# Post-attention projection and expert stage: both layer norms split into two token halves, expert loop reordered by half, expert output moved to other PSUM banks

A Trainium2 kernel in raw Bass, reviewed for correctness before it was run.

## The reference

~~~python
import numpy as np
import jax
import jax.numpy as jnp
def _softmax(x, axis=-1):
    return jax.nn.softmax(x, axis=axis)
def _gelu(x):
    return jax.nn.gelu(x, approximate=True)
def _silu(x):
    return jax.nn.silu(x)
def _sigmoid(x):
    return jax.nn.sigmoid(x)
def _layernorm(x, axis=-1, eps=1e-05):
    m = jnp.mean(x, axis=axis, keepdims=True)
    v = jnp.var(x, axis=axis, keepdims=True)
    return (x - m) / jnp.sqrt(v + eps)
def _scatter_add(tgt, idx, src, axis=0):
    return tgt.at[idx].add(src)
def _segment_sum(src, seg, n):
    return jax.ops.segment_sum(src, seg, n)
kernel_name = 'mk_decoder_postln_d1_seqx_r8_240588'
def setup_inputs(seed: int=0):
    np.random.seed(seed)
    _w = jnp.asarray
    def _rec_inputs():
        import jax
        import jax.numpy as jnp
        _rk = jax.random.key(seed)
        x = -0.000125 + 0.9999 * jax.random.normal(jax.random.fold_in(_rk, 1), (4, 256, 256), jnp.float32)
        _lenS = 256 - jax.random.randint(jax.random.fold_in(_rk, 7), (4,), 0, max(1, 256 // 4) + 1, jnp.int32)
        _lenS2 = 256 - jax.random.randint(jax.random.fold_in(_rk, 8), (4,), 0, max(1, 256 // 4) + 1, jnp.int32)
        itok_BxS_13_99985 = jax.random.randint(jax.random.fold_in(_rk, 11), (4, 256), 13, 99986, jnp.int32)
        _ctx_2048P = jax.random.normal(jax.random.fold_in(_rk, 12), (4, 16, 256), jnp.float32)
        _ctx_2048c = jax.random.dirichlet(jax.random.fold_in(_rk, 512), 0.3 * jnp.ones((16,), jnp.float32), (4, 256))
        _ctx_2048t = jnp.einsum('bsk,bkd->bsd', _ctx_2048c, _ctx_2048P)
        _ctx_2048t = _ctx_2048t * jax.lax.rsqrt(jnp.mean(jnp.square(_ctx_2048t)) + 1e-12) * 0.953939
        ctx_2048 = 6.82029e-06 + 0.0200006 * (_ctx_2048t + 0.3 * jax.random.normal(jax.random.fold_in(_rk, 612), (4, 256, 256), jnp.float32))
        return (x, itok_BxS_13_99985, ctx_2048)
    x, itok_BxS_13_99985, ctx_2048 = _rec_inputs()
    def _L0_attn_setup():
        import jax, jax.numpy as jnp
        import numpy as np
        HIDDEN = 256
        HEADS = 16
        HEAD_DIM = HIDDEN // HEADS
        SCALE = 1.0 / np.sqrt(HEAD_DIM).astype(np.float32)
        key = jax.random.key(seed)
        k1, k2, k3, k4, k5 = jax.random.split(key, 5)
        B, QL = (8, 128)
        NB, BS = (32, 128)
        query = jax.random.normal(k1, (B, QL, HIDDEN), dtype=jnp.float32)
        kv_k = jax.random.normal(k2, (NB, BS, HIDDEN), dtype=jnp.float32)
        kv_v = jax.random.normal(k3, (NB, BS, HIDDEN), dtype=jnp.float32)
        Wq = jax.random.normal(k4, (HIDDEN, HIDDEN), dtype=jnp.float32) * (1.0 / np.sqrt(HIDDEN))
        Wo = jax.random.normal(k5, (HIDDEN, HIDDEN), dtype=jnp.float32) * (1.0 / np.sqrt(HIDDEN))
        return {'query': query, 'kv_k': kv_k, 'kv_v': kv_v, 'Wq': Wq, 'Wo': Wo}
    _L0_attn_all = _L0_attn_setup()
    _L0_attn_in = {k: v for k, v in _L0_attn_all.items() if k in ('kv_k', 'kv_v', 'Wq', 'Wo')}
    del _L0_attn_all
    def _L0_xattn_setup():
        import jax, jax.numpy as jnp
        import numpy as np
        B, S, D = (4, 512, 256)
        E = 4
        F = 1024 // E
        VOCAB = 12500
        key = jax.random.key(seed)
        k1, k2, k3, k4, k5 = jax.random.split(key, 5)
        hidden_states = jax.random.normal(k1, (B, S, D), dtype=jnp.float32)
        token_ids = jax.random.randint(k2, (B, S), 0, VOCAB, dtype=jnp.int64)
        Wg = jax.random.normal(k3, (E, F, D), dtype=jnp.float32) * 0.02
        Wu = jax.random.normal(k4, (E, F, D), dtype=jnp.float32) * 0.02
        Wd = jax.random.normal(k5, (E, D, F), dtype=jnp.float32) * 0.02
        return {'hidden_states': hidden_states, 'token_ids': token_ids, 'Wg': Wg, 'Wu': Wu, 'Wd': Wd}
    _L0_xattn_all = _L0_xattn_setup()
    _L0_xattn_in = {k: v for k, v in _L0_xattn_all.items() if k in ()}
    del _L0_xattn_all
    def _L0_ffn_setup():
        import jax, jax.numpy as jnp
        import numpy as np
        HIDDEN = 256
        FFN = 176
        N_EXPERTS = 64
        TOP_K = 6
        N_SHARED = 2
        SHARED_FFN = FFN * N_SHARED
        ROUTED_SCALING = 1.0
        EPS = 1e-20
        def _moe_forward(x, gate_w, w_gate_up, w_down, ws_gate_up, ws_down):
            T = x.shape[0]
            logits = jnp.einsum('th,eh->te', x.astype(jnp.float32), gate_w.astype(jnp.float32))
            scores = jax.nn.softmax(logits, axis=-1)
            topk_w, topk_ids = jax.lax.top_k(scores, TOP_K)
            topk_w = topk_w / (jnp.sum(topk_w, axis=-1, keepdims=True) + EPS)
            topk_w = topk_w * ROUTED_SCALING
            comb = jnp.zeros((T, N_EXPERTS), dtype=x.dtype)
            comb = comb.at[jnp.arange(T)[:, None], topk_ids].add(topk_w.astype(x.dtype))
            gu = jnp.einsum('th,efh->tef', x, w_gate_up)
            g, u = (gu[..., :FFN], gu[..., FFN:])
            act = jax.nn.silu(g) * u
            act = act * comb[:, :, None]
            routed = jnp.einsum('tef,ehf->th', act, w_down)
            sgu = jnp.einsum('th,fh->tf', x, ws_gate_up)
            sg, su = (sgu[..., :SHARED_FFN], sgu[..., SHARED_FFN:])
            shared = jnp.einsum('tf,hf->th', jax.nn.silu(sg) * su, ws_down)
            return routed + shared
        key = jax.random.key(seed)
        k0, k1, k2, k3, k4, k5 = jax.random.split(key, 6)
        hidden_states = jax.random.normal(k0, (1, 32, HIDDEN), dtype=jnp.float32)
        gate_w = jax.random.normal(k1, (N_EXPERTS, HIDDEN), dtype=jnp.float32) * 0.05
        w_gate_up = jax.random.normal(k2, (N_EXPERTS, 2 * FFN, HIDDEN), dtype=jnp.float32) * 0.02
        w_down = jax.random.normal(k3, (N_EXPERTS, HIDDEN, FFN), dtype=jnp.float32) * 0.02
        ws_gate_up = jax.random.normal(k4, (2 * SHARED_FFN, HIDDEN), dtype=jnp.float32) * 0.02
        ws_down = jax.random.normal(k5, (HIDDEN, SHARED_FFN), dtype=jnp.float32) * 0.02
        return {'hidden_states': hidden_states, 'gate_w': gate_w, 'w_gate_up': w_gate_up, 'w_down': w_down, 'ws_gate_up': ws_gate_up, 'ws_down': ws_down}
    _L0_ffn_all = _L0_ffn_setup()
    _L0_ffn_in = {k: v for k, v in _L0_ffn_all.items() if k in ('gate_w', 'w_gate_up', 'w_down', 'ws_gate_up', 'ws_down')}
    del _L0_ffn_all
    return {'x': x, 'itok_BxS_13_99985': itok_BxS_13_99985, 'ctx_2048': ctx_2048, 'L0_attn_kv_k': _L0_attn_in['kv_k'], 'L0_attn_kv_v': _L0_attn_in['kv_v'], 'L0_attn_Wq': _L0_attn_in['Wq'], 'L0_attn_Wo': _L0_attn_in['Wo'], 'L0_ffn_gate_w': _L0_ffn_in['gate_w'], 'L0_ffn_w_gate_up': _L0_ffn_in['w_gate_up'], 'L0_ffn_w_down': _L0_ffn_in['w_down'], 'L0_ffn_ws_gate_up': _L0_ffn_in['ws_gate_up'], 'L0_ffn_ws_down': _L0_ffn_in['ws_down']}
def reference(x, itok_BxS_13_99985, ctx_2048, L0_attn_kv_k, L0_attn_kv_v, L0_attn_Wq, L0_attn_Wo, L0_ffn_gate_w, L0_ffn_w_gate_up, L0_ffn_w_down, L0_ffn_ws_gate_up, L0_ffn_ws_down):
    import jax
    import jax.numpy as jnp
    def _L0_attn_ref(query, kv_k, kv_v, Wq, Wo):
        import jax, jax.numpy as jnp
        import numpy as np
        HIDDEN = 256
        HEADS = 16
        HEAD_DIM = HIDDEN // HEADS
        SCALE = 1.0 / np.sqrt(HEAD_DIM).astype(np.float32)
        B, QL, _ = query.shape
        NB, BS, _ = kv_k.shape
        KV = NB * BS
        Q = (query @ Wq.T).reshape(B, QL, HEADS, HEAD_DIM)
        K = kv_k.reshape(KV, HEADS, HEAD_DIM)
        V = kv_v.reshape(KV, HEADS, HEAD_DIM)
        scores = jnp.einsum('bqhd,khd->bhqk', Q, K) * SCALE
        attn = jax.nn.softmax(scores, axis=-1)
        out = jnp.einsum('bhqk,khd->bqhd', attn, V).reshape(B, QL, HIDDEN)
        return out @ Wo.T
    def _L0_xattn_ref(hidden_states, token_ids, Wg, Wu, Wd):
        import jax, jax.numpy as jnp
        import numpy as np
        B, S, D = (4, 512, 256)
        E = 4
        F = 1024 // E
        VOCAB = 12500
        tokens_per_expert = VOCAB // E
        tid = jnp.clip(token_ids, 0, VOCAB - 1)
        expert_ids = jnp.minimum(tid // tokens_per_expert, E - 1)
        out = jnp.zeros_like(hidden_states)
        for e in range(E):
            g = jax.nn.silu(jnp.einsum('bsd,fd->bsf', hidden_states, Wg[e]))
            u = jnp.einsum('bsd,fd->bsf', hidden_states, Wu[e])
            y = jnp.einsum('bsf,df->bsd', g * u, Wd[e])
            out = jnp.where((expert_ids == e)[..., None], y, out)
        return out
    def _L0_ffn_ref(hidden_states, gate_w, w_gate_up, w_down, ws_gate_up, ws_down):
        import jax, jax.numpy as jnp
        import numpy as np
        HIDDEN = 256
        FFN = 176
        N_EXPERTS = 64
        TOP_K = 6
        N_SHARED = 2
        SHARED_FFN = FFN * N_SHARED
        ROUTED_SCALING = 1.0
        EPS = 1e-20
        def _moe_forward(x, gate_w, w_gate_up, w_down, ws_gate_up, ws_down):
            T = x.shape[0]
            logits = jnp.einsum('th,eh->te', x.astype(jnp.float32), gate_w.astype(jnp.float32))
            scores = jax.nn.softmax(logits, axis=-1)
            topk_w, topk_ids = jax.lax.top_k(scores, TOP_K)
            topk_w = topk_w / (jnp.sum(topk_w, axis=-1, keepdims=True) + EPS)
            topk_w = topk_w * ROUTED_SCALING
            comb = jnp.zeros((T, N_EXPERTS), dtype=x.dtype)
            comb = comb.at[jnp.arange(T)[:, None], topk_ids].add(topk_w.astype(x.dtype))
            gu = jnp.einsum('th,efh->tef', x, w_gate_up)
            g, u = (gu[..., :FFN], gu[..., FFN:])
            act = jax.nn.silu(g) * u
            act = act * comb[:, :, None]
            routed = jnp.einsum('tef,ehf->th', act, w_down)
            sgu = jnp.einsum('th,fh->tf', x, ws_gate_up)
            sg, su = (sgu[..., :SHARED_FFN], sgu[..., SHARED_FFN:])
            shared = jnp.einsum('tf,hf->th', jax.nn.silu(sg) * su, ws_down)
            return routed + shared
        B, S, H = hidden_states.shape
        x = hidden_states.reshape(-1, H)
        out = _moe_forward(x, gate_w, w_gate_up, w_down, ws_gate_up, ws_down)
        return out.reshape(B, S, H)
    x = _layernorm(x + _L0_attn_ref(x, L0_attn_kv_k, L0_attn_kv_v, L0_attn_Wq, L0_attn_Wo), axis=-1)
    x = _layernorm(x + _L0_xattn_ref(x, itok_BxS_13_99985, ctx_2048, ctx_2048, ctx_2048), axis=-1)
    x = _layernorm(x + _L0_ffn_ref(x, L0_ffn_gate_w, L0_ffn_w_gate_up, L0_ffn_w_down, L0_ffn_ws_gate_up, L0_ffn_ws_down), axis=-1)
    return x
_drawn_inputs = setup_inputs
def setup_inputs(seed=0):
    import zlib
    import numpy as np
    out = dict(_drawn_inputs(seed))
    spreads = {}
    factors = {'L0_ffn_gate_w': 8.0,
     'L0_ffn_w_gate_up': 8.0,
     'L0_ffn_w_down': 8.0,
     'L0_ffn_ws_gate_up': 2.846,
     'L0_ffn_ws_down': 2.839}
    for name, (base, spread) in spreads.items():
        noise = np.random.default_rng([zlib.crc32(name.encode()), seed]).standard_normal(out[name].shape)
        drawn = base * np.exp(spread * noise) if base else spread * noise
        out[name] = jnp.asarray(drawn.astype(out[name].dtype))
    for name, factor in factors.items():
        out[name] = (out[name] * factor).astype(out[name].dtype)
    return out
~~~

## The kernel before

This version passed the check below.

Parts that the change does not touch are left out, as marked.

~~~python
import numpy as np
import concourse.bass as bass
from concourse import mybir
from contextlib import ExitStack
F32 = mybir.dt.float32
BF16 = mybir.dt.bfloat16
I32 = mybir.dt.int32
U32 = mybir.dt.uint32
ALU = mybir.AluOpType
ACT = mybir.ActivationFunctionType
AX = mybir.AxisListType
P = 128
T, D = 1024, 256
DC = D // P
QT = T // P
HEADS, HD = 16, 16
KV = 4096
KT = KV // P
SCALE = 1.0 / 4.0
EPS = 1e-5
GROUPS = [(0, 0), (0, 1), (0, 2), (1, 0), (1, 1), (2, 0)]
RUNS = [(0, 3), (1, 2), (2, 1)]
ROWS = len(GROUPS) * HD
MROWS = 3
RING = 4
AHEAD = 3
HALF = 512
PAIRS = QT * KV // 1024
FIRST_PAIRS = 6
STEPS = 2 * KT
ROWS_AT = (STEPS - 4, STEPS - 1)
STARTED = 3
SLOTS = 4
SG = STEPS // 4
CHS = [1024, 512]
E1 = 4
F1 = 256
VOCAB = 12500
def attention(nc, ctx, a, oT, keep):
    sb = lambda name, shape, dt: ctx.enter_context(nc.sbuf_tensor(name, shape, dt))
    pb = lambda name, shape: ctx.enter_context(nc.psum_tensor(name, shape, F32))
    sem = lambda name: ctx.enter_context(nc.semaphore(name))
# ... lines 43 to 82 left out
    kparts = nc.dram_tensor("kparts", [3, D, KV], BF16, kind="Internal").ap()
    qparts = nc.dram_tensor("qparts", [3, D, T], BF16, kind="Internal").ap()
# ... lines 85 to 113 left out
    LOADED = 2 * len(RUNS) * 16
    NCHS = [KV // ch for ch in CHS]
    UNITS = [("k", 0), ("k", 1), ("q", 0), ("q", 1)] + [("k", i) for i in range(2, NCHS[0])] + [("q", 2), ("q", 3)]
# ... lines 117 to 121 left out
    TURNS = [(0, 0)] + [turn for u in range(len(UNITS)) for turn in ((u + 1, 0), (u, 1)) if turn[0] < len(UNITS)]
    nth_turn = {turn: n + 1 for n, turn in enumerate(TURNS)}
    RING_OF = [(kind, k) for n in range(STEPS)
               for kind, k in [("row", half) for half in range(2) if ROWS_AT[half] == n] + [("block", n)]]
    def bank(kind, k):
        return RING_OF.index((kind, k)) % 3
    LAST_BANKS = [Sb[:, n, :] for n in range(3)] + [Mb[:, n // 2, n % 2 * HALF:(n % 2 + 1) * HALF] for n in range(4)]
# ... lines 129 to 231 left out
    def _(pool):
        order = [0]
        def link(ins):
            order[0] += 1
            ins.then_inc(s_kpo, 1)
            pool.wait_ge(s_kpo, order[0])
        def select(m, compare, base=0, pattern=None, fill=1.0):
            link(nc.gpsimd.affine_select(out=m, in_=m, compare_op=compare, fill=fill, base=base,
                                         pattern=pattern or [[-1, m.shape[1]]], channel_multiplier=1))
# ... lines 241 to 257 left out
        pool.wait_ge(s_zero, 1)
        def pad_v(h, b, nth, waits):
            pool.wait_ge(s_vload[b], 16 * nth)
            if waits:
                pool.wait_ge(s_pv, SLOTS + (h - 1) * SG)
                pool.wait_ge(s_v, h)
            nc.gpsimd.tensor_tensor(vpad[b][:, :, 0:HD], vstage[b][:, :, :],
                                    zero[:, :].rearrange("p (k d) -> p k d", k=KT), ALU.add).then_inc(s_v, 1)
        pad_v(0, 0, 1, False)
        pool.wait_ge(s_v, 1)
# ... lines 268 to 282 left out
        for i in range(NCHS[1]):
# ... lines 284 to 289 left out
            link(nc.gpsimd.tensor_copy(part[:, 1, :], res[:, :]))
            nc.gpsimd.tensor_tensor(part[:, 2, :], res[:, :], part[:, 1, :], ALU.subtract).then_inc(s_kp, 1)
            pool.wait_ge(s_kp, i + 1)
        for h in range(2, RING):
# ... lines 294 to 298 left out
    def _(act):
# ... lines 300 to 312 left out
        def move_rows(h, b, half):
            act.wait_ge(s_mt, 2 * h + half + 1)
            nc.scalar.activation(qstack[b][ROWS:ROWS + MROWS, half * HALF:(half + 1) * HALF],
                                 Sb[ROWS:ROWS + MROWS, bank("row", half), :], ACT.Copy).then_inc(s_qm, 1)
        def exps(h, first, end, last=False):
            for n in range(first, end):
# ... lines 319 to 350 left out
    def _(dve):
        nc.vector.memset(zero[:, :], 0.0).then_inc(s_zero, 1)
        for u, second in TURNS:
            src, res, part = unit(u)
            if second:
                dve.wait_ge(s_hm, nth_turn[u, 1])
                dve.wait_ge(s_rl, nth_turn[u, 0])
                nc.vector.tensor_tensor(part[2], res[:, :], part[1], ALU.subtract).then_inc(s_rl, 1)
            else:
                dve.wait_ge(s_hm, nth_turn[u, 0])
                if u >= 2:
                    dve.wait_ge(s_rl, nth_turn[u - 2, 1])
                nc.vector.tensor_tensor(res[:, :], src[:, :], part[0], ALU.subtract).then_inc(s_rl, 1)
        def link(ins, count):
            ins.then_inc(s_mch, 1)
            dve.wait_ge(s_mch, count)
        CHAIN = 3
# ... lines 368 to 377 left out
        def low_part(h):
            dve.wait_ge(s_mid, h + 1)
            nc.vector.tensor_tensor(m3[:, :, 2], mres2[:, :], m3[:, :, 1], ALU.subtract).then_inc(s_m3, 1)
        def maxima(h, first, chain):
            for j in range(PAIRS):
# ... lines 383 to 402 left out
    def _(pe):
# ... lines 404 to 421 left out
        def max_rows(h, half):
            for qt in range(4):
                last = nc.tensor.matmul(Sb[ROWS:ROWS + MROWS, bank("row", half), qt * P:(qt + 1) * P], m3[:, 4 * half + qt, :],
                                        ident[:, :], start=True, stop=True)
            last.then_inc(s_mt, 1)
        def weigh(h, b, g):
# ... lines 428 to 433 left out
            for c in range(4):
                last = nc.tensor.matmul(Ob[32 * c:32 * c + 32, :], vpad[b % 2][:, 4 * s + c, :],
                                        weights[:, g % SLOTS, c, :], start=(s == 0), stop=(s == SG // 2 - 1),
                                        skip_group_check=True)
            last.then_inc(s_pv, 1)
        def steps(h, b, nth, left, first, end):
            for n in range(first, end):
                half, kt = n // KT, n % KT
# ... lines 442 to 454 left out
                elif n == 1:
                    pe.wait_ge(s_qm, 2)
                nc.tensor.matmul(block_bank(n, left < 1), kstack[b][:, kt * P:(kt + 1) * P],
                                 qstack[b][:, half * HALF:(half + 1) * HALF], start=True, stop=True
                                 ).then_inc(s_st, 1)
                j = n // 2 + FIRST_PAIRS
                if j < PAIRS and left >= 1:
                    pair(h + 1, (b + 1) % RING, j, n % 2, False)
                elif left >= 2:
                    if j == PAIRS and n % 2 == 0:
                        stacked(b + 2, nth)
                    pair(h + 2, (b + 2) % RING, j - PAIRS, n % 2, False)
                if left >= 1 and n >= 5 and n % 4 == 1:
                    weigh(h, b, n // 4 - 1)
                if left < 1 and n >= 8 and n % 4 == 0:
                    weigh(h, b, n // 4 - 2)
        def stacked(b, nth):
            pe.wait_ge(s_stack[b % RING], LOADED * (nth + b // RING - (b % RING == 0)))
        def head(h, b, nth, left):
            steps(h, b, nth, left, STARTED, STEPS)
            if left >= 1:
                b1, nth1 = (b + 1) % RING, nth + (b + 1) // RING
                steps(h + 1, b1, nth1, left - 1, 0, STARTED - 1)
                weigh(h, b, SG - 1)
# ... lines 479 to 483 left out
        for j in range(PAIRS):
            for u in range(2):
                pair(0, 0, j, u, True)
        pe.wait_ge(s_rl, len(TURNS))
        pe.wait_ge(s_const, 1)
# ... lines 489 to 502 left out
            head(h, h % RING, h // RING + 1, min(2, HEADS - 1 - h))
def project_and_experts(nc, ctx, oT, keep):
    sb = lambda name, shape, dt: ctx.enter_context(nc.sbuf_tensor(name, shape, dt))
    sem = lambda name: ctx.enter_context(nc.semaphore(name))
    banks = [ctx.enter_context(nc.psum_tensor(f"bank{i}", [P, 2, HALF], F32)) for i in range(4)]
    x, woT, ctxT, mask, ident = (keep[n] for n in ("x", "woT", "ctxT", "mask", "ident"))
    den = sb("den", [P, 4, P], F32)
    rden = sb("rden", [P, P], F32)
    rres = sb("rres", [P, P], F32)
    rpart = sb("rpart", [P, 3, P], BF16)
    rrow = sb("rrow", [3 * HEADS, T], BF16)
    att = sb("att", [P, DC, T], F32)
    stats = sb("stats", [P, QT, 6], F32)
    mv = sb("mv", [P, QT, 2], F32)
    var = sb("var", [P, QT], F32)
    std = sb("std", [P, QT], F32)
    rstd = sb("rstd", [P, QT], F32)
    x1 = sb("x1", [P, QT, D], F32)
    x1T = sb("x1T", [P, DC, T], F32)
    silu = sb("silu", [P, 2, HALF], F32)
    hid = oT[:, 0:E1 * 2, :].rearrange("p (e f) t -> p e f t", f=2)
    xm = oT[:, E1 * 2:E1 * 4, :].rearrange("p (e c) t -> p e c t", c=DC)
    s_den = sem("s_den")
    s_rden = sem("s_rden")
    s_rrow = sem("s_rrow")
    s_u = sem("s_u")
    s_uc = sem("s_uc")
    s_r = sem("s_r")
    s_dch = sem("s_dch")
    s_att = sem("s_att")
    s_proj = sem("s_proj")
    s_sum = sem("s_sum")
    s_var = sem("s_var")
    s_std = sem("s_std")
    s_x1 = sem("s_x1")
    s_tr = sem("s_tr")
    s_x1T = sem("s_x1T")
    s_xm = [sem("s_xmd"), sem("s_xmp")]
    s_z = sem("s_z")
    s_si = sem("s_si")
    s_h = sem("s_h")
    s_y = sem("s_y")
    s_x2 = sem("s_x2")
    block = ctx.enter_context(nc.Block())
    SPREAD = T // P
    def order_of_z():
        for e in range(E1):
            for half in range(2):
                for f in range(2):
                    yield e, half, f
    @block.sync
    def _(sp):
        for g in range(4):
            sp.dma_start(den[:, g, :], oT[32 * g + HD:32 * g + HD + 1, :, :]).then_inc(s_den, 16)
        sp.wait_ge(s_rden, 1)
        for part in range(3):
            sp.dma_start(rrow[part * HEADS:(part + 1) * HEADS, :].rearrange("h (c t) -> h c t", c=SPREAD),
                         rpart[:, part, :]).then_inc(s_rrow, 16)
    @block.gpsimd
    def _(pool):
        for qt in range(QT):
            pool.wait_ge(s_x1T, qt + 1)
            t = slice(qt * P, (qt + 1) * P)
            for e in (2, 3):
                m = mask[:, e, t].rearrange("p (o t) -> p o t", o=1).broadcast_to([P, DC, P])
                nc.gpsimd.tensor_tensor(xm[:, e, :, t], x1T[:, :, t], m, ALU.mult).then_inc(s_xm[1], 1)
                pool.wait_ge(s_xm[1], 2 * qt + e - 1)
    @block.scalar
    def _(act):
        for c in range(DC):
            act.wait_ge(s_u, c + 1)
            nc.scalar.activation(att[:, c, :], banks[c][:, :, :].rearrange("p a n -> p (a n)"), ACT.Copy
                                 ).then_inc(s_uc, 1)
        def root(nth):
            act.wait_ge(s_var, nth)
            nc.scalar.activation(std[:, :], var[:, :], ACT.Sqrt).then_inc(s_std, 1)
        root(1)
        for qt in range(QT):
            act.wait_ge(s_tr, qt + 1)
            nc.scalar.activation(x1T[:, :, qt * P:(qt + 1) * P], banks[2 + qt % 2][:, 0, 0:D]
                                 .rearrange("p (c n) -> p c n", c=DC), ACT.Copy).then_inc(s_x1T, 1)
        for n in range(4 * E1):
            act.wait_ge(s_z, n + 1)
            if n >= 2:
                act.wait_ge(s_h, n - 1)
            nc.scalar.activation(silu[:, n % 2, :], banks[n % 4][:, 0, :], ACT.Silu).then_inc(s_si, 1)
        root(2)
    @block.vector
    def _(dve):
        order = [0]
        def link(ins):
            order[0] += 1
            ins.then_inc(s_dch, 1)
            dve.wait_ge(s_dch, order[0])
        dve.wait_ge(s_den, 64)
        link(nc.vector.tensor_tensor(den[:, 0:2, :], den[:, 0:2, :], den[:, 2:4, :], ALU.add))
        link(nc.vector.tensor_tensor(den[:, 0, :], den[:, 0, :], den[:, 1, :], ALU.add))
        link(nc.vector.reciprocal(rden[:, :], den[:, 0, :]))
        link(nc.vector.tensor_copy(rpart[:, 0, :], rden[:, :]))
        link(nc.vector.tensor_tensor(rres[:, :], rden[:, :], rpart[:, 0, :], ALU.subtract))
        link(nc.vector.tensor_copy(rpart[:, 1, :], rres[:, :]))
        nc.vector.tensor_tensor(rpart[:, 2, :], rres[:, :], rpart[:, 1, :], ALU.subtract).then_inc(s_rden, 1)
        dve.wait_ge(s_uc, DC)
        for n in range(2 * DC):
            half, c = n // DC, n % DC
            t = slice(half * HALF, (half + 1) * HALF)
            dve.wait_ge(s_r, n + 1)
            nc.vector.tensor_tensor(att[:, c, t], banks[2 + c][:, half, :], att[:, c, t], ALU.mult
                                    ).then_inc(s_att, 1)
        def statistics(nth, qt, bank, base):
            nc.vector.tensor_tensor(base, bank, base, ALU.add).then_inc(s_sum, 1)
            dve.wait_ge(s_sum, nth)
            link(nc.vector.bn_stats(stats[:, qt, :], base))
            link(nc.vector.bn_aggr(mv[:, qt, :], stats[:, qt, :]))
        def deviations(nth):
            nc.vector.tensor_scalar(var[:, :], mv[:, :, 1], EPS, None, ALU.add).then_inc(s_var, 1)
            dve.wait_ge(s_std, nth)
            link(nc.vector.reciprocal(rstd[:, :], std[:, :]))
        def normalise(qt, out, base, done):
            nc.vector.tensor_scalar(out, base, mv[:, qt, 0:1], rstd[:, qt:qt + 1], ALU.subtract,
                                    ALU.mult).then_inc(done, 1)
        for qt in range(QT):
            dve.wait_ge(s_proj, qt + 1)
            statistics(qt + 1, qt, banks[qt % 2][:, 0, 0:D], x[:, qt, :])
        deviations(1)
        for qt in range(QT):
            normalise(qt, x1[:, qt, :], x[:, qt, :], s_x1)
        for qt in range(QT):
            dve.wait_ge(s_x1T, qt + 1)
            t = slice(qt * P, (qt + 1) * P)
            for e in (0, 1):
                m = mask[:, e, t].rearrange("p (o t) -> p o t", o=1).broadcast_to([P, DC, P])
                nc.vector.tensor_tensor(xm[:, e, :, t], x1T[:, :, t], m, ALU.mult).then_inc(s_xm[0], 1)
        for n, (e, half, f) in enumerate(order_of_z()):
            dve.wait_ge(s_si, n + 1)
            nc.vector.tensor_tensor(hid[:, e, f, half * HALF:(half + 1) * HALF], banks[n % 4][:, 0, :],
                                    silu[:, n % 2, :], ALU.mult).then_inc(s_h, 1)
        dve.wait_ge(s_x1, QT)
        for qt in range(QT):
            dve.wait_ge(s_y, qt + 1)
            statistics(QT + qt + 1, qt, banks[qt % 2][:, 0, 0:D], x1[:, qt, :])
        deviations(2)
        for qt in range(QT):
            normalise(qt, x[:, qt, :], x1[:, qt, :], s_x2)
    @block.tensor
    def _(pe):
        for c in range(DC):
            for half in range(2):
                for j in range(2):
                    for q in range(4):
                        last = nc.tensor.matmul(banks[c][32 * q:32 * q + 32, half, :], keep["pick"][:, j, :],
                                                oT[:, 8 * c + 2 * q + j, half * HALF:(half + 1) * HALF],
                                                start=(j == 0), stop=(j == 1), skip_group_check=True)
            last.then_inc(s_u, 1)
        pe.wait_ge(s_rrow, 3 * 16)
        for n in range(2 * DC):
            half, c = n // DC, n % DC
            nc.tensor.matmul(banks[2 + c][:, half, :], keep["spread"][:, 8 * c:8 * c + 8, :]
                             .rearrange("h q m -> h (q m)"), rrow[:, half * HALF:(half + 1) * HALF],
                             start=True, stop=True).then_inc(s_r, 1)
        for qt in range(QT):
            if qt % (QT // 2) == 0:
                pe.wait_ge(s_att, DC * (qt // (QT // 2) + 1))
            if qt >= 2:
                pe.wait_ge(s_sum, qt - 1)
            for c in range(DC):
                last = nc.tensor.matmul(banks[qt % 2][:, 0, 0:D], att[:, c, qt * P:(qt + 1) * P], woT[:, c, :],
                                        start=(c == 0), stop=(c == DC - 1))
            last.then_inc(s_proj, 1)
        for qt in range(QT):
            pe.wait_ge(s_x1, qt + 1)
            if qt >= 2:
                pe.wait_ge(s_x1T, qt - 1)
            for c in range(DC):
                last = nc.tensor.transpose(banks[2 + qt % 2][:, 0, c * P:(c + 1) * P], x1[:, qt, c * P:(c + 1) * P],
                                           ident)
            last.then_inc(s_tr, 1)
        pe.wait_ge(s_x1T, QT)
        for n, (e, half, f) in enumerate(order_of_z()):
            pe.wait_ge(s_xm[e // 2], QT * (half + 1))
            if n >= 4:
                pe.wait_ge(s_h, n - 3)
            for c in range(DC):
                last = nc.tensor.matmul(banks[n % 4][:, 0, :], ctxT[:, e, c, f * P:(f + 1) * P],
                                        xm[:, e, c, half * HALF:(half + 1) * HALF], start=(c == 0), stop=(c == DC - 1))
            last.then_inc(s_z, 1)
        pe.wait_ge(s_h, 4 * E1)
        for qt in range(QT):
            if qt >= 2:
                pe.wait_ge(s_sum, QT + qt - 1)
            for e in range(E1):
                for f in range(2):
                    last = nc.tensor.matmul(banks[qt % 2][:, 0, 0:D], hid[:, e, f, qt * P:(qt + 1) * P],
                                            ctxT[:, e, f, :], start=(e == 0 and f == 0), stop=(e == E1 - 1 and f == 1))
            last.then_inc(s_y, 1)
NE, FFN, TOPK = 64, 176, 6
FC = FFN // 2
SF = 2 * FFN
SFC = SF // FC
UNROLL = 4
TILES = -(-((T * TOPK + NE * (P - 1)) // P) // UNROLL) * UNROLL
ALL = TILES + UNROLL
PICKS = QT * TOPK
ROW = D + NE
FP16 = mybir.dt.float16
def mixture(nc, ctx, a, keep, out):
    sb = lambda name, shape, dt: ctx.enter_context(nc.sbuf_tensor(name, shape, dt))
    pb = lambda name, shape: ctx.enter_context(nc.psum_tensor(name, shape, F32))
    sem = lambda name: ctx.enter_context(nc.semaphore(name))
    x2, gateT, swgu, swd, ident, iota, before, upto, onesb, onesf = (keep[n] for n in (
        "x", "gateT", "swgu", "swd", "ident", "iota", "before", "upto", "onesb", "onesf"))
    iota16 = sb("iota16", [P, P], FP16)
    token = sb("token", [P, QT], F32)
    spare = sb("spare", [P, 1], F32)
    zero = sb("zero3", [P, D], F32)
    x2T = sb("x2T", [P, DC, T], F32)
    logits = sb("logits", [P, QT, NE], F32)
    red = sb("red", [P, 4, QT], F32)
    scores = sb("scores", [P, QT, NE], F32)
    top = sb("top", [P, QT, 8], F32)
    topi = sb("topi", [P, QT, 8], U32)
    topf = sb("topf", [P, QT, 8], F32)
    chosen = sb("chosen", [P, TOPK, QT, NE], F32)
    place = sb("place", [P, TOPK, QT, NE], F32)
    anyj = sb("anyj", [P, QT, NE], BF16)
    picked = sb("picked", [P, QT, NE], F32)
    weight = sb("weight", [P, QT, NE], F32)
    filled = sb("filled", [P, NE], I32)
    tilesi = sb("tilesi", [P, NE], I32)
    tiles = sb("tiles", [P, NE], F32)
    ends = sb("ends", [P, NE], F32)
    base = sb("base", [P, NE], F32)
    where = sb("where", [P, QT, NE], F32)
    slotf = sb("slotf", [P, PICKS], F32)
    sloti = sb("sloti", [P, 3, PICKS], I32)
    rowf = sb("rowf", [P, PICKS], FP16)
    tilef = sb("tilef", [P, PICKS], F32)
    is_row = sb("is_row", [P, PICKS, P], FP16)
# ... lines 741 to 762 left out
    silu = [sb(f"silu{b}", [P, FFN], F32) for b in range(2)]
    hid = [sb(f"hid{b}", [P, FFN], F32) for b in range(2)]
    hidT = [sb(f"hidT{b}", [FC, 2 * P], F32) for b in range(2)]
    ssilu = [sb(f"ssilu{b}", [P, SF], F32) for b in range(2)]
# ... lines 767 to 770 left out
    acc2 = sb("acc2", [P, QT, D], F32)
    stats = sb("stats3", [P, QT, 6], F32)
    mv = sb("mv3", [P, QT, 2], F32)
    var = sb("var3", [P, QT], F32)
    std = sb("std3", [P, QT], F32)
    rstd = sb("rstd3", [P, QT], F32)
    shift = sb("shift", [P, QT // 2], F32)
    A = [pb(f"A{b}", [P, HALF]) for b in range(2)]
    G = [pb(f"G{b}", [P, HALF]) for b in range(2)]
    H = [pb(f"H{b}", [P, HALF]) for b in range(2)]
    Y = [pb(f"Y{b}", [P, HALF]) for b in range(2)]
    count_row, count_col, end_col = A[1][:, 0:NE], A[1][0:NE, NE:NE + 1], A[1][0:NE, NE + 1:NE + 2]
    owner_all, found_at = A[1][:, P:P + ALL], A[1][:, 2 * P:2 * P + ALL]
    SHARED = [(G[0], G[1]), (H[1], A[0])]
    rows = nc.dram_tensor("rows", [T, ROW], F32, kind="Internal").ap()
    sums = [nc.dram_tensor(f"sums{b}", [T + P, D], F32, kind="Internal").ap() for b in range(2)]
    by_tile = lambda m: m.rearrange("(q p) d -> p q d", p=P)
    s_po = sem("m_po")
    s_pc = sem("m_pc")
# ... lines 790 to 813 left out
    s_acc = sem("m_acc")
    s_sum = sem("m_sum")
    s_src = sem("m_src")
    s_dst = sem("m_dst")
# ... lines 818 to 841 left out
    ROUNDS = TILES // UNROLL
    LEAST = T * TOPK // P // UNROLL
    HT = QT // 2
    SPAN = 4
# ... lines 846 to 870 left out
    def _(sp):
        sp.dma_start(by_tile(rows[:, 0:D]), x2).then_inc(s_xd, 16)
        sp.dma_start(by_tile(sums[1][0:T, :]), x2).then_inc(s_sum, 16)
        sp.wait_ge(s_pc, 1)
        for b in range(2):
            sp.dma_start(sums[b][T:T + P, :], zero[:, :]).then_inc(s_sum, 16)
        sp.wait_ge(s_wt, 1)
        sp.dma_start(by_tile(rows[:, D:ROW]), weight[:, :, :]).then_inc(s_xd, 16)
# ... lines 879 to 885 left out
        sp.wait_ge(s_acc, QT)
        sp.dma_start(by_tile(sums[0][0:T, :]), acc[:, :, :]).then_inc(s_sum, 16)
        def step(n, r):
            sp.wait_ge(s_dn, n + 1)
# ... lines 890 to 904 left out
        for b in range(2):
            q = slice(b * HT, (b + 1) * HT)
            sp.wait_ge(s_y[b], HT)
            sp.dma_start(out[:, q, :], acc[:, q, :]).then_inc(s_out, 16)
        sp.wait_ge(s_out, 32)
    @block.gpsimd
    def _(pool):
        order = [0]
        def link(ins):
            order[0] += 1
            ins.then_inc(s_po, 1)
            pool.wait_ge(s_po, order[0])
        link(nc.gpsimd.iota(iota16[:, :], [[1, P]], base=0, channel_multiplier=0, allow_small_or_imprecise_dtypes=True))
        link(nc.gpsimd.iota(token[:, :], [[P, QT]], base=1, channel_multiplier=1, allow_small_or_imprecise_dtypes=True))
# ... lines 919 to 921 left out
        def shared(qt):
            b = qt % 2
            pool.wait_ge(s_ss, 2 * (qt + 1))
            if qt >= 2:
                pool.wait_ge(s_st, qt - 1)
            nc.gpsimd.tensor_tensor(shid[b][:, :], ssilu[b][:, :], sup[b][:, :], ALU.mult).then_inc(s_sh, 1)
            pool.wait_ge(s_sh, qt + 1)
        for qt in range(3):
# ... lines 930 to 932 left out
        nc.gpsimd.tensor_tensor(weight[:, :, :], picked[:, :, :], red[:, 3, :].rearrange("p (q o) -> p q o", o=1)
                                .broadcast_to([P, QT, NE]), ALU.mult).then_inc(s_wt, 1)
        pool.wait_ge(s_wt, 1)
        for qt in range(3, QT - 1):
# ... lines 937 to 941 left out
        for r in range(UNROLL):
            pool.wait_ge(s_src, r + 1)
            gather(r)
            if r == 1:
                shared(QT - 1)
        pool.wait_ge(s_sum, 64)
        def step(n, r):
            pool.wait_ge(s_tx, n + 1)
# ... lines 950 to 957 left out
            nc.gpsimd.indirect_dma_start(sums[r % 2], bass.IndirectOffsetOnAxis(ap=dst[r][:, :], axis=0), yt[r][:, :], None,
                                         compute_op=ALU.add).then_inc(s_add[r % 2], 16)
        steps(pool, step)
        for b in range(2):
            pool.wait_ge(s_back[b], 32)
            for qt in range(b * HT + HT // 2, (b + 1) * HT):
                nc.gpsimd.tensor_tensor(acc[:, qt, :], acc[:, qt, :], acc2[:, qt, :], ALU.add).then_inc(s_pa, 1)
                pool.wait_ge(s_pa, qt - HT // 2 * (b + 1) + 1)
    @block.scalar
    def _(act):
# ... lines 968 to 1020 left out
        for b in range(2):
            h = slice(b * HT, (b + 1) * HT)
            act.wait_ge(s_var, b + 1)
            nc.scalar.activation(std[:, h], var[:, h], ACT.Sqrt).then_inc(s_std, 1)
            if b == 0:
                act.wait_ge(s_shift, 1)
                for qt in range(HT):
                    nc.scalar.activation(acc[:, qt, :], acc[:, qt, :], ACT.Identity, scale=rstd[:, qt:qt + 1],
                                         bias=shift[:, qt:qt + 1]).then_inc(s_y[0], 1)
    @block.vector
    def _(dve):
        order = [0]
        def link(ins, wait=True):
            order[0] += 1
            ins.then_inc(s_ch, 1)
            if wait:
                dve.wait_ge(s_ch, order[0])
        spread = lambda v: v.rearrange("p (q o) -> p q o", o=1).broadcast_to([P, QT, NE])
        dve.wait_ge(s_lg, 1)
        lg = Y[1][:, :].rearrange("p (q e) -> p q e", e=NE)
        link(nc.vector.tensor_reduce(red[:, 0, :], lg, AX.X, ALU.max))
        nc.vector.tensor_tensor(logits[:, :, :], lg, spread(red[:, 0, :]), ALU.subtract).then_inc(s_sub, 1)
        dve.wait_ge(s_ex, 1)
        link(nc.vector.tensor_reduce(red[:, 1, :], scores[:, :, :], AX.X, ALU.add))
        link(nc.vector.reciprocal(red[:, 2, :], red[:, 1, :]))
        link(nc.vector.tensor_tensor(scores[:, :, :], scores[:, :, :], spread(red[:, 2, :]), ALU.mult))
        for qt in range(QT):
            link(nc.vector.max(top[:, qt, :], scores[:, qt, :]), wait=(qt == QT - 1))
        for qt in range(QT):
            link(nc.vector.max_index(topi[:, qt, :], top[:, qt, :], scores[:, qt, :]), wait=(qt == QT - 1))
        link(nc.vector.tensor_copy(topf[:, :, :], topi[:, :, :]))
        experts = iota[:, 0:NE].rearrange("p (o e) -> p o e", o=1).broadcast_to([P, QT, NE])
        for j in range(TOPK):
            link(nc.vector.tensor_tensor(chosen[:, j, :, :], experts, spread(topf[:, :, j]), ALU.is_equal),
                 wait=(j == TOPK - 1))
        nc.vector.tensor_reduce(anyj[:, :, :], chosen[:, :, :, :].rearrange("p j q e -> p (q e) j"), AX.X,
                                ALU.max).then_inc(s_any, 1)
        link(nc.vector.tensor_reduce(red[:, 0, :], top[:, :, 0:TOPK], AX.X, ALU.add))
        link(nc.vector.tensor_scalar(red[:, 1, :], red[:, 0, :], 1e-20, None, ALU.add))
        nc.vector.reciprocal(red[:, 3, :], red[:, 1, :]).then_inc(s_any, 1)
        dve.wait_ge(s_rank, 1)
        link(nc.vector.tensor_scalar(filled[:, :], count_row, float(P - 1), None, ALU.add), wait=False)
        link(nc.vector.tensor_scalar(cfill[:, 0:1], count_col, float(P - 1), None, ALU.add))
        link(nc.vector.tensor_scalar(cfill[:, 1:2], cfill[:, 0:1], 7, None, ALU.logical_shift_right))
# ... lines 1065 to 1072 left out
        for j in range(TOPK):
            link(nc.vector.tensor_tensor(place[:, j, :, :], chosen[:, j, :, :], where[:, :, :], ALU.mult),
                 wait=False)
        link(nc.vector.tensor_scalar(rounds[0:1, 0:1], ends[0:1, NE - 1:NE], float(UNROLL - 1), None, ALU.add))
        nc.vector.tensor_scalar(rounds[0:1, 1:2], rounds[0:1, 0:1], 2, None, ALU.logical_shift_right).then_inc(s_row, 1)
        dve.wait_ge(s_ce, 1)
        link(nc.vector.tensor_copy(cend[:, :], end_col))
        nc.vector.tensor_scalar(past[:, :], iota[0:NE, 0:ALL], cend[:, 0:1], None, ALU.is_ge).then_inc(s_past, 1)
        link(nc.vector.tensor_reduce(slotf[:, :], place[:, :, :, :].rearrange("p j q e -> p (j q) e"), AX.X, ALU.add))
        link(nc.vector.tensor_copy(sloti[:, 0, :], slotf[:, :]))
        link(nc.vector.tensor_scalar(sloti[:, 1, :], sloti[:, 0, :], P - 1, None, ALU.bitwise_and), wait=False)
        link(nc.vector.tensor_scalar(sloti[:, 2, :], sloti[:, 0, :], 7, None, ALU.logical_shift_right))
        link(nc.vector.tensor_copy(rowf[:, :], sloti[:, 1, :]), wait=False)
        link(nc.vector.tensor_copy(tilef[:, :], sloti[:, 2, :]))
        dve.wait_ge(s_ow, 1)
        nc.vector.tensor_scalar(owner[:, :], owner_all[0:1, :], float(NE - 1), None, ALU.min).then_inc(s_row, 1)
        link(nc.vector.tensor_scalar(ownerf[:, :], owner_all, float(NE - 1), None, ALU.min), wait=False)
        dve.wait_ge(s_pc, 1)
        for n in range(PICKS):
# ... lines 1092 to 1096 left out
            nc.vector.tensor_scalar(is_tile[:, n, :], iota16[:, 0:ALL], tilef[:, n:n + 1], token[:, n % QT:n % QT + 1],
                                    ALU.is_equal, ALU.mult).then_inc(s_oh, 1)
        dve.wait_ge(s_fd, PICKS)
        link(nc.vector.tensor_copy(found[:, :], found_at))
        link(nc.vector.tensor_scalar(source[:, :], found[:, :], -1.0, 0.0, ALU.add, ALU.max), wait=False)
        link(nc.vector.tensor_scalar(empty[:, :], found[:, :], 0.0, spare[:, 0:1], ALU.is_equal, ALU.mult))
        nc.vector.scalar_tensor_tensor(out=target[:, :], in0=found[:, :], scalar=-1.0, in1=empty[:, :], op0=ALU.add,
                                       op1=ALU.add).then_inc(s_idx, 1)
        def multiply(n, b):
            dve.wait_ge(s_si, n + 1)
            after(dve, s_th, n - 1, n, 2)
            nc.vector.tensor_tensor(hid[b][:, :], G[b][:, FFN:2 * FFN], silu[b][:, :], ALU.mult).then_inc(s_h, 1)
        multiply(0, 0)
        def step(n, r):
# ... lines 1111 to 1116 left out
            nc.vector.scalar_tensor_tensor(out=wsel[b][:, :], in0=iota[:, 0:NE], scalar=ownerf[:, bass.ds(n, 1)],
                                           in1=xg[r][:, D:ROW], op0=ALU.is_equal, op1=ALU.mult).then_inc(s_ws, 1)
            multiply(n + 1, (r + 1) % 2)
            dve.wait_ge(s_ws, n + 1)
            nc.vector.tensor_reduce(wcol[b][:, :], wsel[b][:, :], AX.X, ALU.add).then_inc(s_wc, 1)
            dve.wait_ge(s_wc, n + 1)
            dve.wait_ge(s_dn, n + 1)
            after(dve, s_add[r % 2], added(n, r), n, UNROLL)
            nc.vector.tensor_scalar(yt[r][:, :], Y[b][:, 0:D], wcol[b][:, 0:1], None, ALU.mult).then_inc(s_yc, 1)
        steps(dve, step)
        def sums_of(b):
            dve.wait_ge(s_back[b], 32)
            first = b * HT
            for qt in range(first, first + HT // 2):
                link(nc.vector.tensor_tensor(acc[:, qt, :], acc[:, qt, :], acc2[:, qt, :], ALU.add),
                     wait=(qt == first + HT // 2 - 1))
            for qt in range(first, first + HT):
                if qt == first + HT // 2:
                    dve.wait_ge(s_pa, (b + 1) * HT // 2)
                link(nc.vector.bn_stats(stats[:, qt, :], acc[:, qt, :]), wait=(qt == first + HT - 1))
            for qt in range(first, first + HT):
                link(nc.vector.bn_aggr(mv[:, qt, :], stats[:, qt, :]), wait=(qt == first + HT - 1))
            nc.vector.tensor_scalar(var[:, first:first + HT], mv[:, first:first + HT, 1], EPS, None, ALU.add
                                    ).then_inc(s_var, 1)
        def deviations(b):
            h = slice(b * HT, (b + 1) * HT)
            dve.wait_ge(s_std, b + 1)
            link(nc.vector.reciprocal(rstd[:, h], std[:, h]))
        sums_of(0)
        deviations(0)
        link(nc.vector.tensor_tensor(shift[:, :], mv[:, 0:HT, 0], rstd[:, 0:HT], ALU.mult))
        nc.vector.tensor_scalar(shift[:, :], shift[:, :], -1.0, None, ALU.mult).then_inc(s_shift, 1)
        sums_of(1)
        deviations(1)
        for qt in range(HT, QT):
            nc.vector.tensor_scalar(acc[:, qt, :], acc[:, qt, :], mv[:, qt, 0:1], rstd[:, qt:qt + 1], ALU.subtract,
                                    ALU.mult).then_inc(s_y[1], 1)
    @block.tensor
    def _(pe):
# ... lines 1156 to 1205 left out
        SOUGHT = {4: (0, 1), 5: (1, 3), 6: (3, TOPK)}
        for qt in range(QT):
# ... lines 1208 to 1211 left out
            if qt == 2:
                pe.wait_ge(s_ct, 1)
                nc.tensor.matmul(end_col, upto, ctilef[:, :], start=True, stop=True).then_inc(s_ce, 1)
            shared_rest(qt)
            if qt == 1:
                ranks()
            if qt == 2:
                pe.wait_ge(s_past, 1)
                nc.tensor.matmul(owner_all, onesb[0:NE, :], past[:, :], start=True, stop=True).then_inc(s_ow, 1)
            for n in range(*(QT * j for j in SOUGHT.get(qt, (0, 0)))):
                find(n)
# ... lines 1223 to 1241 left out
        def step(n, r):
            b = r % 2
            pe.wait_ge(s_h, n + 1)
            after(pe, s_hT, n - 1, n, 2)
            for f in range(2):
# ... lines 1247 to 1258 left out
def program(nc, a, out):
    with ExitStack() as whole:
        def kept(name, shape, dt=F32):
            t = whole.enter_context(nc.sbuf_tensor(name, shape, dt))
            return t[tuple(slice(None) for _ in shape)]
        keep = {
# ... lines 1265 to 1279 left out
            "s_ld": whole.enter_context(nc.semaphore("s_ld")),
        }
        with nc.sbuf_tensor("oT", [P, HEADS, T], F32) as oT:
# ... lines 1283 to 1288 left out
def kernel(x, itok_BxS_13_99985, ctx_2048, L0_attn_kv_k, L0_attn_kv_v, L0_attn_Wq, L0_attn_Wo, L0_ffn_gate_w,
# ... lines 1290 to 1314 left out
    a = {n: nc.dram_tensor(n + "_in", v.shape, mybir.dt.from_np(v.dtype), kind="ExternalInput").ap()
         for n, v in arrays.items()}
    out = nc.dram_tensor("out", (P, QT, D), F32, kind="ExternalOutput").ap()
# ... lines 1318 to 1321 left out
~~~

## The change

The change shortens the serial stretches around the two layer norms in `project_and_experts`. Each norm now handles four token tiles at a time through one `norm` helper. It batches `bn_stats` and `bn_aggr` with one wait per batch, and ScalarE takes the square root per half. The expert loop runs all experts for the first token half before the second. Down-projections of the first half therefore need only half of the hidden products, and they write the second bank of `banks[0]` and `banks[1]` so that they can overlap the last gate products.

~~~diff
--- before.py
+++ after.py
@@ -544,11 +544,12 @@
     s_y = sem("s_y")
     s_x2 = sem("s_x2")
     block = ctx.enter_context(nc.Block())
     SPREAD = T // P
+    HT = QT // 2
     def order_of_z():
-        for e in range(E1):
-            for half in range(2):
+        for half in range(2):
+            for e in range(E1):
                 for f in range(2):
                     yield e, half, f
     @block.sync
     def _(sp):
@@ -572,12 +573,14 @@
         for c in range(DC):
             act.wait_ge(s_u, c + 1)
             nc.scalar.activation(att[:, c, :], banks[c][:, :, :].rearrange("p a n -> p (a n)"), ACT.Copy
                                  ).then_inc(s_uc, 1)
-        def root(nth):
-            act.wait_ge(s_var, nth)
-            nc.scalar.activation(std[:, :], var[:, :], ACT.Sqrt).then_inc(s_std, 1)
-        root(1)
+        def root(nth, half):
+            h = slice(half * HT, (half + 1) * HT)
+            act.wait_ge(s_var, 2 * nth + half + 1)
+            nc.scalar.activation(std[:, h], var[:, h], ACT.Sqrt).then_inc(s_std, 1)
+        for half in range(2):
+            root(0, half)
         for qt in range(QT):
             act.wait_ge(s_tr, qt + 1)
             nc.scalar.activation(x1T[:, :, qt * P:(qt + 1) * P], banks[2 + qt % 2][:, 0, 0:D]
                                  .rearrange("p (c n) -> p c n", c=DC), ACT.Copy).then_inc(s_x1T, 1)
@@ -585,16 +588,18 @@
             act.wait_ge(s_z, n + 1)
             if n >= 2:
                 act.wait_ge(s_h, n - 1)
             nc.scalar.activation(silu[:, n % 2, :], banks[n % 4][:, 0, :], ACT.Silu).then_inc(s_si, 1)
-        root(2)
+        for half in range(2):
+            root(1, half)
     @block.vector
     def _(dve):
         order = [0]
-        def link(ins):
+        def link(ins, wait=True):
             order[0] += 1
             ins.then_inc(s_dch, 1)
-            dve.wait_ge(s_dch, order[0])
+            if wait:
+                dve.wait_ge(s_dch, order[0])
         dve.wait_ge(s_den, 64)
         link(nc.vector.tensor_tensor(den[:, 0:2, :], den[:, 0:2, :], den[:, 2:4, :], ALU.add))
         link(nc.vector.tensor_tensor(den[:, 0, :], den[:, 0, :], den[:, 1, :], ALU.add))
         link(nc.vector.reciprocal(rden[:, :], den[:, 0, :]))
@@ -608,26 +613,26 @@
             t = slice(half * HALF, (half + 1) * HALF)
             dve.wait_ge(s_r, n + 1)
             nc.vector.tensor_tensor(att[:, c, t], banks[2 + c][:, half, :], att[:, c, t], ALU.mult
                                     ).then_inc(s_att, 1)
-        def statistics(nth, qt, bank, base):
-            nc.vector.tensor_tensor(base, bank, base, ALU.add).then_inc(s_sum, 1)
-            dve.wait_ge(s_sum, nth)
-            link(nc.vector.bn_stats(stats[:, qt, :], base))
-            link(nc.vector.bn_aggr(mv[:, qt, :], stats[:, qt, :]))
-        def deviations(nth):
-            nc.vector.tensor_scalar(var[:, :], mv[:, :, 1], EPS, None, ALU.add).then_inc(s_var, 1)
-            dve.wait_ge(s_std, nth)
-            link(nc.vector.reciprocal(rstd[:, :], std[:, :]))
-        def normalise(qt, out, base, done):
-            nc.vector.tensor_scalar(out, base, mv[:, qt, 0:1], rstd[:, qt:qt + 1], ALU.subtract,
-                                    ALU.mult).then_inc(done, 1)
-        for qt in range(QT):
-            dve.wait_ge(s_proj, qt + 1)
-            statistics(qt + 1, qt, banks[qt % 2][:, 0, 0:D], x[:, qt, :])
-        deviations(1)
-        for qt in range(QT):
-            normalise(qt, x1[:, qt, :], x[:, qt, :], s_x1)
+        def norm(nth, ready, bank_of, base, out, done):
+            for half in range(2):
+                tiles = range(half * HT, (half + 1) * HT)
+                h = slice(half * HT, (half + 1) * HT)
+                for qt in tiles:
+                    dve.wait_ge(ready, qt + 1)
+                    nc.vector.tensor_tensor(base[:, qt, :], bank_of(qt), base[:, qt, :], ALU.add).then_inc(s_sum, 1)
+                    dve.wait_ge(s_sum, nth * QT + qt + 1)
+                    link(nc.vector.bn_stats(stats[:, qt, :], base[:, qt, :]), wait=(qt == tiles[-1]))
+                for qt in tiles:
+                    link(nc.vector.bn_aggr(mv[:, qt, :], stats[:, qt, :]), wait=(qt == tiles[-1]))
+                nc.vector.tensor_scalar(var[:, h], mv[:, h, 1], EPS, None, ALU.add).then_inc(s_var, 1)
+                dve.wait_ge(s_std, 2 * nth + half + 1)
+                link(nc.vector.reciprocal(rstd[:, h], std[:, h]))
+                for qt in tiles:
+                    nc.vector.tensor_scalar(out[:, qt, :], base[:, qt, :], mv[:, qt, 0:1], rstd[:, qt:qt + 1],
+                                            ALU.subtract, ALU.mult).then_inc(done, 1)
+        norm(0, s_proj, lambda qt: banks[qt % 2][:, 0, 0:D], x, x1, s_x1)
         for qt in range(QT):
             dve.wait_ge(s_x1T, qt + 1)
             t = slice(qt * P, (qt + 1) * P)
             for e in (0, 1):
@@ -637,14 +642,9 @@
             dve.wait_ge(s_si, n + 1)
             nc.vector.tensor_tensor(hid[:, e, f, half * HALF:(half + 1) * HALF], banks[n % 4][:, 0, :],
                                     silu[:, n % 2, :], ALU.mult).then_inc(s_h, 1)
         dve.wait_ge(s_x1, QT)
-        for qt in range(QT):
-            dve.wait_ge(s_y, qt + 1)
-            statistics(QT + qt + 1, qt, banks[qt % 2][:, 0, 0:D], x1[:, qt, :])
-        deviations(2)
-        for qt in range(QT):
-            normalise(qt, x[:, qt, :], x1[:, qt, :], s_x2)
+        norm(1, s_y, lambda qt: banks[qt % 2][:, 1, 0:D], x1, x, s_x2)
     @block.tensor
     def _(pe):
         for c in range(DC):
             for half in range(2):
@@ -685,15 +685,16 @@
             for c in range(DC):
                 last = nc.tensor.matmul(banks[n % 4][:, 0, :], ctxT[:, e, c, f * P:(f + 1) * P],
                                         xm[:, e, c, half * HALF:(half + 1) * HALF], start=(c == 0), stop=(c == DC - 1))
             last.then_inc(s_z, 1)
-        pe.wait_ge(s_h, 4 * E1)
         for qt in range(QT):
+            if qt % HT == 0:
+                pe.wait_ge(s_h, 2 * E1 * (qt // HT + 1))
             if qt >= 2:
                 pe.wait_ge(s_sum, QT + qt - 1)
             for e in range(E1):
                 for f in range(2):
-                    last = nc.tensor.matmul(banks[qt % 2][:, 0, 0:D], hid[:, e, f, qt * P:(qt + 1) * P],
+                    last = nc.tensor.matmul(banks[qt % 2][:, 1, 0:D], hid[:, e, f, qt * P:(qt + 1) * P],
                                             ctxT[:, e, f, :], start=(e == 0 and f == 0), stop=(e == E1 - 1 and f == 1))
             last.then_inc(s_y, 1)
 NE, FFN, TOPK = 64, 176, 6
 FC = FFN // 2
~~~

## The check

The check is the build for the chip, then a run in the instruction-level simulator with its race detector on. The run must end, and the outputs must be finite and agree with the reference within bounds. The ways it can end:

A. it passes
B. a data race: two accesses to the same memory (SBUF, PSUM or DRAM) that nothing orders, a PSUM bank conflict among them
C. a semaphore race: a wait that different increments can meet, or an increment or clear that is not ordered with a wait and can change what the wait sees
D. deadlock or hang: instructions wait on each other for ever, whether the build finds the cycle, the simulator stops, or the run times out
E. NaN or inf turns up in an output or on the way
F. wrong values: finite, but they differ from the reference by more than the check allows
G. a read of memory that was never written or still holds another tile's data, or an access out of bounds
H. the build refuses the kernel: no space, an operand or instruction that the hardware rules do not allow, or a check of the builder such as low-precision accumulation
I. the chip stops the program with an error

## The review, before the run

**PSUM for the expert output (highest risk).** The full wait `s_h >= 16` before the y matmuls is gone. PE leaves the z loop having waited only for `s_h >= n - 3 = 12`. ScalarE and VectorE may therefore still be reading z results 12 to 15 in `banks[0..3][:, 0, :]`.
- The y matmuls now write `banks[qt % 2][:, 1, 0:D]`. Each `banks[i]` is `[P, 2, HALF]` fp32, so index 1 is a separate 2 KiB bank and there is no collision.
- The last user of that bank was the u product, copied out by ScalarE. The chain is `s_uc`, then VectorE's `dve.wait_ge(s_uc, DC)`, then `s_att`, on which PE waits. It is closed.
- Reuse by y: tile `qt` waits `s_sum >= QT + qt - 1`. For qt=2 that is 9, which is the sum of tile 0 in the second norm. This is right for two alternating banks.
- `norm(1, ...)` reads `banks[qt % 2][:, 1, 0:D]`, matching the writer.

**Hidden products.** With `half` outermost, n=0..7 is exactly half 0 (4 experts × 2 chunks). The wait `2 * E1 * (qt // HT + 1)` gives 8 for tiles 0–3 and 16 for tiles 4–7. Tiles 0–3 read columns 0..511 of `hid`, all written by n<8. PE and VectorE share `order_of_z`, and ScalarE needs only n.

**Masked inputs.** `s_xm[e // 2]` gains 2 per tile. The wait `QT * (half + 1)` is 8 after tiles 0–3 and 16 after all, so the new order asks for the right counts. The z bank reuse (`s_h >= n - 3`) and `silu` reuse (`s_h >= n - 1`) depend only on n.

**s_var and s_std.** VectorE raises `s_var` once per half, to 1,2 and then 3,4. ScalarE waits `2 * nth + half + 1`, giving the same values, and VectorE waits for the same numbers on `s_std`.
- `var[:, h]` is rewritten in the second norm only after VectorE saw the first norm's `s_std`.
- `std[:, h]` is rewritten only after `s_var >= 3`, which follows the linked reciprocal.

**Batched link.** `order` counts unwaited instructions too, so the final wait needs every increment.
- All `bn_stats` of a half finish before its `bn_aggr`, and all `bn_aggr` finish before `var` is formed.
- The sum feeding each `bn_stats` is waited on by `s_sum >= nth * QT + qt + 1`.
- `mixture` already used the same idiom in the passing version.

**Unwaited normalisation.** Half 0's normalisations may still be running when half 1 starts. They touch tiles 0–3 of `x`, `x1`, `mv` and `rstd`, while half 1 writes only tiles 4–7. Across norms, `dve.wait_ge(s_x1, QT)` covers reuse of `x`, `x1`, `mv` and `rstd`. PE's reads of `x1` for the transposes are ordered through `s_tr`, `s_x1T` and VectorE's wait on it.

**Deadlock.**
- First norm: PE's projection of tile 4 needs `s_sum >= 3` and tile 5 needs 4, both from half 0. VectorE then waits only for ScalarE's root, which sits before the `x1T` copies. Tile 6 needs 5, which comes from half 1 after `s_proj >= 5`.
- ScalarE's second root precedes its transpose copies, but VectorE needs no transpose to raise `s_var` to 2.
- Second norm: all z and silu work is issued before it, y tiles 0 and 1 need no sum, and later tiles follow as above.

**Arguments and shapes.** `norm(0, ...)` uses base `x` and out `x1`; `norm(1, ...)` swaps them, as the old code did. `mv[:, h, 1]` is `[P, 4]`, matching `var[:, h]`. `HT` is defined locally.

**Numerics.** The arithmetic and each y accumulation order are unchanged.

The place deserving the least trust is the relaxed `s_h` wait before y. The bank change and the half-major order close it.

A 94%, B 2%, C 1%, D 1%, E 0.3%, F 0.7%, G 0.4%, H 0.5%, I 0.1%

Forecast: A

## The result

The version passed the check.

## An earlier try

An earlier version of this change failed with a data race:

~~~text
PsumBankConflict: PSUM bank conflict (core 0): Activation READ(bank0) and the earlier PE WRITE(bank0) both use PSUM bank 0, partitions 0-31, and nothing orders them: the earlier instruction is PE instruction #3312 and engine Activation is only synchronized with PE instructions through #3302. Two engines may not access one 2048-byte PSUM bank within the same 32-partition quadrant at the same time, reads included and whether or not their bytes overlap (here partitions 0-127 on PE and 0-127 on Activation): the bank is one single-ported RAM per partition and the hardware does not arbitrate. On trn2 the NEFF runs to completion and NRT reports TRAINIUM_NC_ERROR_TYPE_PSUM_COLLISION (NRT_EXEC_COMPLETED_WITH_ERR, code 1004), a colliding read can return corrupted data and a colliding Activation or DVE write is mostly dropped; measured for every pairing of a PE write, an Activation read or write and a DVE read or write in one block, clean across quadrants and across banks. Order the two with a semaphore wait, or put them on different banks. (neuron-cc's scheduler fences such pairs, in a pass concourse does not run; Tile serializes the accesses to each PSUM bank.)
[cut]
~~~

From that version to this one:

~~~diff
--- before.py
+++ after.py
@@ -637,19 +637,19 @@
             t = slice(qt * P, (qt + 1) * P)
             for e in (0, 1):
                 m = mask[:, e, t].rearrange("p (o t) -> p o t", o=1).broadcast_to([P, DC, P])
                 nc.vector.tensor_tensor(xm[:, e, :, t], x1T[:, :, t], m, ALU.mult).then_inc(s_xm[0], 1)
         for n, (e, half, f) in enumerate(order_of_z()):
             dve.wait_ge(s_si, n + 1)
             nc.vector.tensor_tensor(hid[:, e, f, half * HALF:(half + 1) * HALF], banks[n % 4][:, 0, :],
                                     silu[:, n % 2, :], ALU.mult).then_inc(s_h, 1)
         dve.wait_ge(s_x1, QT)
-        norm(1, s_y, lambda qt: banks[qt % 2][:, 0, 0:D], x1, x, s_x2)
+        norm(1, s_y, lambda qt: banks[qt % 2][:, 1, 0:D], x1, x, s_x2)
     @block.tensor
     def _(pe):
         for c in range(DC):
             for half in range(2):
                 for j in range(2):
                     for q in range(4):
                         last = nc.tensor.matmul(banks[c][32 * q:32 * q + 32, half, :], keep["pick"][:, j, :],
                                                 oT[:, 8 * c + 2 * q + j, half * HALF:(half + 1) * HALF],
                                                 start=(j == 0), stop=(j == 1), skip_group_check=True)
@@ -687,19 +687,19 @@
                                         xm[:, e, c, half * HALF:(half + 1) * HALF], start=(c == 0), stop=(c == DC - 1))
             last.then_inc(s_z, 1)
         for qt in range(QT):
             if qt % HT == 0:
                 pe.wait_ge(s_h, 2 * E1 * (qt // HT + 1))
             if qt >= 2:
                 pe.wait_ge(s_sum, QT + qt - 1)
             for e in range(E1):
                 for f in range(2):
-                    last = nc.tensor.matmul(banks[qt % 2][:, 0, 0:D], hid[:, e, f, qt * P:(qt + 1) * P],
+                    last = nc.tensor.matmul(banks[qt % 2][:, 1, 0:D], hid[:, e, f, qt * P:(qt + 1) * P],
                                             ctxT[:, e, f, :], start=(e == 0 and f == 0), stop=(e == E1 - 1 and f == 1))
             last.then_inc(s_y, 1)
 NE, FFN, TOPK = 64, 176, 6
 FC = FFN // 2
 SF = 2 * FFN
 SFC = SF // FC
 UNROLL = 4
 TILES = -(-((T * TOPK + NE * (P - 1)) // P) // UNROLL) * UNROLL
 ALL = TILES + UNROLL
~~~

## Why

The riskiest place is the start of the expert output on TensorE, and the earlier try decides it. The old `pe.wait_ge(s_h, 4 * E1)` held every y matmul until all 16 hidden products existed. The new wait asks for 8 at tile 0. The strongest wait PE has already passed is `pe.wait_ge(s_h, n - 3)` at n=15, which is 12.

So hidden products 0 to 11 are done when y begins. The results of n=12 to 15, in `banks[0..3][:, 0, :]`, may still be unread.

The earlier try wrote y to `banks[qt % 2][:, 0, 0:D]`, and tile 0 lands where z result 12 lies. ScalarE reads that bank at n=0, 4, 8 and 12, and the value 12 of `s_h` covers the first three. For that read ScalarE waits on `s_z`, which covers z matmuls but not the y matmuls after them. Later y tiles in this bank wait for `s_sum` of at least 9, which VectorE raises only after all its products. That leaves tile 0 against the Silu of n=12, matching the tool's "both use PSUM bank 0". VectorE's own read of the same result had no order either, though the message as printed names only Activation.

The repair changes the index from 0 to 1 in two places, the PE write and VectorE's `bank_of`. Each half of `[P, 2, HALF]` in fp32 is 2 KiB, so index 1 is another bank.
- Its last reader was the ScalarE copy of the u product. The order runs `s_uc`, then `dve.wait_ge(s_uc, DC)`, then `s_att`, on which PE waits before projecting.
- Reuse between y tiles is ordered by `pe.wait_ge(s_sum, QT + qt - 1)`. Tile 2 asks for 9, the sum of tile 0.
- Had only one of the two places changed, VectorE would have added a bank that y never wrote. Not run.

The early start also rests on the order of `order_of_z()`. With `half` outermost, n=0 to 7 are four experts times two chunks of half 0, so `s_h` of 8 covers what tiles 0 to 3 read. In the old order the first eight were experts 0 and 1 over both halves. The 12 products already waited for would have been experts 0 to 2, and tile 0 would have read slices of `hid` for expert 3 with nothing ordering their writes. Not run.

The norm counts agree.
- VectorE raises `s_var` to 1, 2, 3, 4, and ScalarE waits for `2 * nth + half + 1`, the same four values. VectorE waits for the same values of `s_std`.
- `link(..., wait=False)` still adds to `order[0]`, so the last wait of a batch covers every `bn_stats` before the first `bn_aggr`, and every `bn_aggr` before `var`.
- Leaving the unwaited instructions out of `order[0]` would have let that wait pass early. Not run.

There is no cycle in the first norm. Projection tiles 4 and 5 need `s_sum` of 3 and 4, both raised in half 0. VectorE then waits only for a root that ScalarE issues before its transpose copies.

Both tries share the rest of the change, and the final one passed. The evidence does not show each norm wait to be needed, since no run shown leaves one of them out, and it shows no timing gain.

## On a chip

No chip run is shown. The Trainium skill's page "PSUM — Partial Sum Buffer" reports that accesses to different banks ran clean on trn2 and that same-bank, same-quadrant pairs raise a collision, which supports the bank choice. Timing on the chip and the accuracy of its square-root table stay open.

## The review in hindsight

The forecast of A was right. The deciding step was the first one: "PE leaves the z loop having waited only for `s_h >= n - 3 = 12`." From that count the review named results 12 to 15 in `banks[0..3][:, 0, :]` as possibly unread. It then checked that the y matmuls write index 1, a separate 2 KiB bank.

That is the place where the earlier try failed, and the index is all that differs between the two versions. The review also traced the new bank back to its last reader through `s_uc` and `s_att`, and did not stop at noting that the address differs.

The second step that mattered was counting n=0 to 7 as the whole of half 0, which makes the wait of 8 sufficient. The counts for `s_var`, `s_std` and `s_sum` agree with the code. No real flaw is visible in the review.

## What to carry to other kernels

When a full wait before a matmul stage is relaxed so that the stage overlaps the one before, work out the strongest wait the engine still holds and list which PSUM results may be unread. Compare whole banks per 32-partition quadrant, since reads and disjoint bytes collide too. Give the new output a bank whose last use by another engine is ordered by a chain you can quote, and check that the producer loop's order makes the smaller count cover everything that is read.
